# A change to a kernel

A Trainium2 kernel in raw Bass. Each change is traced through the code before it is run; then its result is given, and at the end why.

## The inputs

The reference program's inputs, by name, type and shape:

~~~text
x: float32 [8, 256, 256]
ctx_1024: float32 [8, 120, 256]
L0_ffn_w1_w: float32 [1024, 256]
L0_ffn_w1_s: float32 [1024]
L0_ffn_w2_w: float32 [1024, 256]
L0_ffn_w2_s: float32 [1024]
L0_ffn_h1_w: float32 [1024, 1024]
L0_ffn_h1_s: float32 [1024]
L0_ffn_h2_w: float32 [1024, 1024]
L0_ffn_h2_s: float32 [1024]
L0_ffn_w3_w: float32 [256, 1024]
L0_ffn_w3_s: float32 [256]
~~~

## The kernel

This version passes the check below. Parts that the changes do not touch are left out, as marked.

~~~python
import concourse.bass as bass
from concourse import mybir
from contextlib import ExitStack
NB = 8
TB = 256
D = 256
S = 120
F = 1024
NT = 4
TT = 512
NC = 2
EPS = 1e-5
NP = 7
ORDER = {0: (0, 5, 1, 2, 3, 4, 6), 1: (0, 1, 2, 3, 4, 5, 6)}
FRESH = {0: (0, 1), 1: (0, 1, 5)}
BLOCK = {0: 0, 5: 1, 6: 3}
STORED = {2: 0, 3: 1, 4: 2, 1: 3}
FILLED = {(0, 0): 0, (0, 1): 28, (0, 2): 56, (1, 0): 72, (1, 1): 100, (1, 2): 128, (2, 0): 144}
ENTRIES = {(0, 0): 0, (0, 1): 7, (0, 2): 14, (1, 0): 15, (1, 1): 22, (1, 2): 29}
RING = 8
WRING = 3
TURN = ((4, 5, 6, 7, 0, 1), (6, 7, 0, 1, 4, 5))
TURN0 = (6, 7, 0, 1, 4, 5)
FIRST = (0, 1, 4, 5)
SETS = ((6, 7, 0, 1), (2, 3, 4, 5))
SPIN = (18, 1, 1, 2)
def xattn_ffn(nc, x, ctx_tok, ctx_feat, w12, h1, h2, w3, cols, s3, out):
    f32, f32r, u16, i32 = mybir.dt.float32, mybir.dt.float32r, mybir.dt.uint16, mybir.dt.int32
    bf16 = mybir.dt.bfloat16
    ALU, ACT = mybir.AluOpType, mybir.ActivationFunctionType
    AX = mybir.AxisListType
    ctx = ExitStack()
    with ctx:
        def sb(name, shape, dt, where=ctx):
            return where.enter_context(nc.sbuf_tensor(name, shape, dt))
        def sem(name):
            return ctx.enter_context(nc.semaphore(name))
        ident = sb("ident", [128, 128], f32)
# ... lines 39 to 61 left out
            gX = sb("gX", [128, 2, TB], f32, early)
            gSL = sb("gSL", [128, TB], f32, early)
            gA = sb("gA", [128, 8, TB], f32, early)
            gB = sb("gB", [128, 8, TB], f32, early)
            gy = sb("gy", [128, 2, D], f32, early)
        xs = sb("xs", [128, 16, D], f32)
        H = [sb("H0", [128, 8, 2, TT], f32), sb("H1", [128, 8, 2, TT], f32)]
        TR = sb("TR", [128, RING, 2, TT], f32r)
        WR = [sb(f"WR{i}", [128, 4 * 512], f32r) for i in range(WRING)]
        W12 = sb("W12", [128, 2, 2, 2, 512], f32r)
        X = sb("X", [128, 2, 2, 2, TT], f32r)
        SLY = sb("SLY", [128, 4, TT], f32)
        SL, Y = SLY[:, 0:2, :], SLY[:, 2:4, :]
        ct = sb("ct", [128, 2, 2, D], f32)
        cf = sb("cf", [128, 2, 2, 2, S], f32)
        xn = [sb(f"xn{i}", [128, 2, 2, D], f32) for i in range(2)]
        xt = sb("xt", [128, 2, 2, TB], f32)
        gl = sb("gl", [S, 2, TB], f32)
        hh = sb("hh", [S, 2, TB], f32)
        st = sb("st", [128, 2, 4, 2, 9], f32)
        mv = sb("mv", [128, 2, 4, 2, 2], f32)
        rs = sb("rs", [128, 2, 4, 2], f32)
        wS = {n: nc.dram_tensor(f"blocks_{n}", [len(STORED), 128, 4, 512], bf16, kind="Internal").ap() for n in ("h1", "h2")}
        P = [ctx.enter_context(nc.psum_tensor(f"P{i}", [128, 512], f32)) for i in range(8)]
        s_x0 = [sem("s_in0a"), sem("s_in0b")]
        s_x = [sem(f"s_in{b}") for b in range(NB)]
        s_cf = [sem(f"s_cf{t}") for t in range(NT)]
        s_ct = [sem(f"s_ct{t}") for t in range(NT)]
        e_cf, e_ct = sem("e_cf"), sem("e_ct")
        s_sc, s_s3 = sem("s_sc"), sem("s_s3")
        s_w12 = [sem(f"s_w12{i}") for i in range(2)]
        s_raw = [sem(f"s_raw{i}") for i in range(4)]
        s_comb = sem("s_comb")
        s_S = [sem(f"s_S{i}") for i in range(4)]
        s_w = [sem(f"s_w{i}") for i in range(WRING)]
        s_chk = [sem(f"s_chk{i}") for i in range(4)]
        s_id, s_one, s_mh, s_eps, s_pad = sem("s_id"), sem("s_one"), sem("s_mh"), sem("s_eps"), sem("s_pad")
        s_st = [sem("s_st1"), sem("s_st2")]
        s_mv = [sem("s_mv1"), sem("s_mv2")]
        s_rs = [sem("s_rs1"), sem("s_rs2")]
        s_xn = [sem("s_xn1"), sem("s_xn2")]
        s_tr = [sem("s_tr1"), sem("s_tr2")]
        s_xt, s_gl, s_X0 = sem("s_xt"), sem("s_gl"), sem("s_X0")
        s_s, s_o = sem("s_s"), sem("s_o")
        e_mv, e_rs, e_xn, e_tr, e_xt, e_s = (sem(f"e_{n}") for n in ("mv", "rs", "xn", "tr", "xt", "s"))
        e_gl, e_h, e_o, e_x2, e_X0 = (sem(f"e_{n}") for n in ("gl", "h", "o", "x2", "X0"))
        s_h, s_x2, s_X1 = sem("s_h"), sem("s_x2"), sem("s_X1")
        s_mm1, s_sl, s_g = sem("s_mm1"), sem("s_sl"), sem("s_g")
        s_td, s_hi, s_lo, s_tf, s_pre = sem("s_td"), sem("s_hi"), sem("s_lo"), sem("s_tf"), sem("s_pre")
        s_p, s_sn, s_cd, s_ge = sem("s_p"), sem("s_sn"), sem("s_cd"), sem("s_ge")
        s_m4, s_y, s_y2, s_out = sem("s_m4"), sem("s_y"), sem("s_y2"), sem("s_out")
        s_ab, s_fl, s_fp, s_ft = sem("s_ab"), sem("s_fl"), sem("s_fp"), sem("s_ft")
        g_w, g_in, g_out = sem("g_w"), sem("g_in"), sem("g_out")
        g_st, g_mv, g_ve, g_rs, g_xn, g_tr = (sem(f"g_{n}") for n in ("st", "mv", "ve", "rs", "xn", "tr"))
        g_xt, g_s, g_gl, g_h, g_o, g_x2 = (sem(f"g_{n}") for n in ("xt", "s", "gl", "h", "o", "x2"))
        g_m, g_sl, g_A, g_B, g_C, g_m3, g_y, g_y2 = (sem(f"g_{n}") for n in ("m", "sl", "A", "B", "C", "m3", "y", "y2"))
        x_v = x.rearrange("(b p j) d -> b p j d", j=2, p=128)
        out_v = out.rearrange("(b p j) d -> b p j d", j=2, p=128)
        def side(b):
            return P[2 + b % 2]
        def piece(j):
            return P[(2, 5)[j]]
        def half_done(eng, j, early, n, late):
            if j == 0:
                eng.wait_ge(early, n)
            else:
                eng.wait_ge(late, 1)
        def gate_no(t, m, p=1):
            return 8 * p + m if t == 0 else 8 + 8 * t + m
        def bank1(t, i, p=1):
            return P[(TURN0 if (t, p) == (0, 0) else TURN[t % 2])[i % 6]]
        def tokens1(t, p):
            return slice(p * TB, (p + 1) * TB) if t == 0 else slice(0, TT)
        def nth(L, s):
            return ORDER[L].index(s)
        def fill(c, L, s, kk):
            return FILLED[c, L] + 4 * nth(L, s) + kk
        def fill4(c, half, k):
            return FILLED[c, 2] + 8 * (1 - half) + k
        def source(c, L):
            return H[(c + L) % 2]
        def target(c, L):
            return H[(c + L + 1) % 2]
        def layer_no(c, L):
            return 2 * c + L
        def bank(c, L, s, m):
            if L == 0 and s in (0, 5):
                return P[FIRST[m]]
            return P[SETS[(s + L) % 2][m]]
        def entry(c, L, s):
            return ENTRIES[c, L] + nth(L, s)
        def product_done(eng, c, L, s, m):
            if m < 3:
                eng.wait_ge(s_p, 3 * (7 * layer_no(c, L) + nth(L, s)) + m + 1)
            else:
                eng.wait_ge(s_tf, fill(c, L, s, 3) + 1)
        def consumed(eng, t, i, p=1):
            eng.wait_ge((s_sl, s_g)[i % 2], gate_no(t, i // 2, p) + 1)
        def consumed_last(eng, t, n):
            consumed(eng, t, max(i for i in range(16) if TURN[t % 2][i % 6] == n))
        KEPT = {0: 0, 1: 4, 2: 8}
        ADDED = {(0, 0): 0, (0, 1): 8, (1, 0): 20, (1, 1): 28}
        TOTAL = {(0, 1): 0, (1, 1): 4, (0, 0): 8}
        def kept(eng, c, L, s, m):
            eng.wait_ge(s_sn, 12 * layer_no(c, L) + KEPT[s] + m + 1)
        def added(eng, c, L, blk, m):
            eng.wait_ge(s_cd, ADDED[c, L] + TOTAL[blk] + m + 1)
        def weights_in(eng, r):
            eng.wait_ge(s_w[r % WRING], 16 * (r // WRING + 1))
        GELU = ({(0, 0): 0, (0, 1): 4, (1, 1): 8, (1, 0): 12}, {(0, 1): 0, (1, 1): 4, (0, 0): 8, (1, 0): 12})
        def gelu_done(eng, c, L, k, half):
            eng.wait_ge(s_ge, 16 * (2 * c + L) + GELU[L][k // 4, half] + k % 4 + 1)
        def source_ready(eng, c, L, k, half):
            if L == 0:
                eng.wait_ge(s_g, gate_no(2 * c + half, k) + 1)
            else:
                gelu_done(eng, c, 0, k, half)
        PLAIN = {0: (0, 0), 3: (1, 1), 5: (1, 0)}
        SUMS = {1: ((0, 1), (0, 0), (0, 0), 0), 2: ((1, 1), (0, 0), (0, 0), 4), 6: ((1, 0), (0, 0), (0, 0), 8),
                4: ((1, 1), (0, 1), (0, 1), 12)}
        def tile(buf, block, kk):
            return buf[:, 4 * block[0] + kk, block[1], :]
        PAIRS = ((0, 0), (0, 1), (1, 1), (1, 0))
        def raw(p):
            L, a = PAIRS[p]
            return H[L][:, 4 * a:4 * a + 4, 1, :].bitcast(bf16)
        def raw_left(eng, p):
            eng.wait_ge(s_S[p], 16)
        def operand(c, L, s, kk):
            return tile(source(c, L), PLAIN[s] if s in PLAIN else SUMS[s][2], kk)
        TESTS = 22
        BESIDE = {(0, 0, 2): (0,), (0, 0, 6): (1, 2), (0, 1, 0): (3,), (0, 1, 1): (4,), (0, 1, 2): (5,),
# ... lines 194 to 197 left out
        def beside(c, L, s):
            return BESIDE.get((c, L, s), ())
        def tested(i):
            if i < 9:
                n = 2 + i % 2
            elif i < 13:
                n = 1 - i % 2
            else:
                n = (2, 3, 0, 1)[(i - 13) % 4]
            if n >= 2:
                return (SL, Y)[n - 2].rearrange("p a t -> p (a t)")
            return (xn[0], xt)[n][:, :, :, :].rearrange("p a b d -> p (a b d)")
        def reuse(eng, r):
            c, L = max(at for at, n in ENTRIES.items() if n <= r)
            if L < 2:
                eng.wait_ge(s_tf, FILLED[c, L] + 4 * (r - ENTRIES[c, L]) + 4)
            else:
                eng.wait_ge(s_tf, FILLED[c + 1, 0])
        block = ctx.enter_context(nc.Block())
        @block.sync
        def _(eng):
            def load_x(b):
                eng.dma_start(xs[:, 2 * b:2 * b + 2, :], x_v[b]).then_inc(s_x[b], 16)
            def load_cf(t):
                if t >= 2:
                    eng.wait_ge(s_s, 2 * (t - 1))
                eng.dma_start(cf[:, t % 2, :, :, :], ctx_feat[:, t, :, :, :]).then_inc(s_cf[t], 16)
            def load_ct(t):
                if t >= 2:
                    eng.wait_ge(s_o, 2 * (t - 1))
                eng.dma_start(ct[:, t % 2, :, :], ctx_tok[:, 2 * t:2 * t + 2, :]).then_inc(s_ct[t], 16)
            def sums_out(p):
                eng.wait_ge(s_comb, 4 * (p + 1))
                L, a = PAIRS[p]
                dst = wS[("h1", "h2")[L]][:, :, 2 * a:2 * a + 2, :].rearrange("s p k o -> p s (k o)")
                eng.dma_start(dst, raw(p)).then_inc(s_S[p], 16)
            def load_check(i):
                if i in (0, 1, 13, 14):
                    eng.wait_ge(s_g, gate_no(1 if i < 2 else 3, 7) + 1)
                elif i in (9, 10):
                    eng.wait_ge(s_s, 8)
                elif i < 13:
                    eng.wait_ge(s_fl, i - 1)
                else:
                    eng.wait_ge(s_fl, i - 3)
                if i < 4:
                    eng.dma_start(tested(i), w12[:, i // 2, i % 2, :, :].rearrange("p k o -> p (k o)")).then_inc(s_chk[i % 4], 16)
                elif i < 6:
                    eng.dma_start(tested(i).rearrange("p (k o) -> p k o", k=4), w3[:, 4 * (i - 4):4 * (i - 3), :]).then_inc(s_chk[i % 4], 16)
                else:
                    k, blks = divmod((i - 6) % 8, 2)
                    eng.dma_start(tested(i).rearrange("p (k o) -> p k o", k=2),
                                  (h1, h2)[(i - 6) // 8][:, k, 2 * blks:2 * blks + 2, :]).then_inc(s_chk[i % 4], 16)
            for j in range(2):
                eng.dma_start(xs[:, j, :], x_v[0, :, j, :]).then_inc(s_x0[j], 16)
            eng.dma_start(cf[:, 0, 0, :, :], ctx_feat[:, 0, 0, :, :]).then_inc(e_cf, 16)
            load_x(1)
            eng.dma_start(ct[:, 0, 0, :], ctx_tok[:, 0, :]).then_inc(e_ct, 16)
            eng.dma_start(cf[:, 0, 1, :, :], ctx_feat[:, 0, 1, :, :]).then_inc(s_cf[0], 16)
            eng.dma_start(ct[:, 0, 1, :], ctx_tok[:, 1, :]).then_inc(s_ct[0], 16)
            load_x(2)
            eng.dma_start(sc[:, :], cols).then_inc(s_sc, 16)
            eng.wait_ge(s_w12[0], 16)
            load_x(3)
            eng.wait_ge(s_w12[1], 16)
            load_cf(1)
            load_ct(1)
            load_x(4)
            load_x(5)
            load_cf(2)
            load_ct(2)
            sums_out(0)
            load_x(6)
            load_x(7)
            sums_out(1)
            load_cf(3)
            load_ct(3)
            sums_out(2)
            sums_out(3)
            eng.dma_start(s3b[:, :], s3.broadcast_to([128, D])).then_inc(s_s3, 16)
            for i in range(9):
                load_check(i)
            for q in range(4):
                eng.wait_ge(s_y2, q + 1)
                b = (2, 3, 0, 1)[q]
                eng.dma_start(out_v[b], xs[:, 2 * b:2 * b + 2, :]).then_inc(s_out, 16)
            for i in range(9, TESTS):
                load_check(i)
            for q in range(2):
                eng.wait_ge(s_y2, 4 + q + 1)
                eng.dma_start(out_v[6 + q], xs[:, 12 + 2 * q:14 + 2 * q, :]).then_inc(s_out, 16)
            for j in range(4):
                eng.wait_ge(s_y2, 6 + j + 1)
                eng.dma_start(out_v[4 + j // 2, :, j % 2, :], xs[:, 8 + j, :]).then_inc(s_out, 16)
            eng.wait_ge(s_ft, 1)
            v = eng.value_load(ft[0:1, 0:1].bitcast(i32))
            with eng.If(v != 0):
                eng.wait_ge(s_out, 16 * (NB + 2))
                for v_, n in enumerate(("w1", "w2")):
                    for i in range(2):
                        eng.dma_start(gw[n][:, :, i * 512:(i + 1) * 512], w12[:, i, v_, :, :]).then_inc(g_w, 16)
                for n, w in (("h1", h1), ("h2", h2), ("w3", w3)):
                    eng.dma_start(gw[n][:], w).then_inc(g_w, 16)
                for b in range(NB):
                    if b:
                        eng.wait_ge(g_out, 16 * b)
                    eng.dma_start(gx[:, :, :], x_v[b]).then_inc(g_in, 16)
                    eng.dma_start(gcf[:, :, :], ctx_feat[:, b // 2, b % 2, :, :]).then_inc(g_in, 16)
                    eng.dma_start(gct[:, :], ctx_tok[0:S, b, :]).then_inc(g_in, 16)
                    eng.wait_ge(g_y2, b + 1)
# ... lines 308 to 311 left out
        def _(eng):
            eng.memset(mhalf[:, :], -0.5).then_inc(s_mh, 1)
            eng.memset(ident[:, :], 0.0).then_inc(s_id, 1)
            eng.wait_ge(s_id, 1)
            eng.affine_select(out=ident[:, :], in_=ident[:, :], compare_op=ALU.not_equal, fill=1.0,
                              base=0, pattern=[[-1, 128]], channel_multiplier=1).then_inc(s_id, 1)
            eng.memset(ones[:, :], 1.0).then_inc(s_one, 1)
            eng.wait_ge(s_mh, 1)
            def rstd(norm, b):
                eng.wait_ge(s_mv[norm], b + 1)
                eng.tensor_tensor(rs[:, norm, b % 4, :], mv[:, norm, b % 4, :, 1], mhalf[:, :], ALU.pow).then_inc(s_rs[norm], 1)
            def rstd_half(norm, j):
                half_done(eng, j, e_mv, norm + 1, s_mv[norm])
                eng.tensor_tensor(rs[:, norm, 0, j:j + 1], mv[:, norm, 0, j, 1:2], mhalf[:, 0:1],
                                  ALU.pow).then_inc(e_rs if j == 0 else s_rs[norm], 1)
            def load_w12(i):
                eng.dma_start(W12[:, i, :, :, :], w12[:, i, :, :, :]).then_inc(s_w12[i], 16)
            def place(r):
                return WR[r % WRING][:, :]
            def load_block(r, w, blk):
                if r >= WRING:
                    reuse(eng, r - WRING)
                eng.dma_start(place(r).rearrange("p (k o) -> p k o", k=4), w[:, :, blk, :]).then_inc(s_w[r % WRING], 16)
            def load_w(c, L, s):
                load_block(entry(c, L, s), (h1, h2)[L], BLOCK[s])
            def load_w3(c):
                r = ENTRIES[c, 2]
                reuse(eng, r - WRING)
                eng.dma_start(place(r).rearrange("p (k o) -> p k o", k=8), w3).then_inc(s_w[r % WRING], 16)
            def load_raw(p):
                L, a = PAIRS[p]
                for k in range(2):
                    eng.dma_start(raw(p)[:, :, k * 512:(k + 1) * 512], (h1, h2)[L][:, 2 * a + k, :, :]).then_inc(s_raw[p], 16)
            def load_sum(c, L, s):
                r = entry(c, L, s)
                if r >= WRING:
                    reuse(eng, r - WRING)
                for p in range(4):
                    if PAIRS[p][0] == L:
                        eng.wait_ge(s_S[p], 16)
                eng.dma_start(place(r), wS[("h1", "h2")[L]][STORED[s]].rearrange("p k o -> p (k o)")).then_inc(s_w[r % WRING], 16)
            rstd_half(0, 0)
            rstd_half(0, 1)
            for i in range(2):
                load_w12(i)
            rstd(0, 1)
            eng.wait_ge(s_rs[0], 2)
            eng.tensor_scalar(xn[0][:, 1, 0, :], xs[:, 2, :], mv[:, 0, 1, 0, 0:1], rs[:, 0, 1, 0:1],
                              ALU.subtract, ALU.mult).then_inc(e_xn, 1)
            rstd_half(1, 0)
            rstd_half(1, 1)
            rstd(1, 1)
            load_w(0, 0, 0)
# ... lines 365 to 414 left out
        def _(eng):
            def magnitude(i):
                eng.wait_ge(s_chk[i % 4], 16 * (i // 4 + 1))
                eng.activation(tested(i), tested(i), ACT.Abs).then_inc(s_ab, 1)
            def table(func):
                eng.activation(spare[:, :], mhalf[:, :], func)
            def copy_t(b):
                eng.wait_ge(s_tr[0], b + 1)
                if b >= 2:
                    eng.wait_ge(s_s, b - 1)
                eng.activation(xt[:, b % 2, :, :], side(b)[:, :].rearrange("p (c t) -> p c t", c=2),
                               ACT.Copy).then_inc(s_xt, 1)
            def act_s(b):
                eng.wait_ge(s_s, b + 1)
                if b >= 2:
                    eng.wait_ge(s_h, b - 1)
                eng.activation(gl[:, b % 2, :], side(b)[0:S, 0:TB], ACT.Gelu_apprx_tanh).then_inc(s_gl, 1)
            def first(b):
                t = b // 2
                eng.wait_ge(s_tr[1], b + 1)
                if t >= 2 and b % 2 == 0:
                    eng.wait_ge(s_mm1, 16 * t)
                eng.activation(X[:, t % 2, 0, :, (b % 2) * TB:(b % 2 + 1) * TB],
                               side(b)[:, :].rearrange("p (c t) -> p c t", c=2), ACT.Copy).then_inc(s_X0, 1)
            def copy_half(j):
                half_done(eng, j, e_tr, 1, s_tr[0])
                eng.activation(xt[:, 0, :, j * 128:(j + 1) * 128], piece(j)[:, 0:TB].rearrange("p (c t) -> p c t", c=2),
                               ACT.Copy).then_inc(e_xt if j == 0 else s_xt, 1)
            def act_half(j):
                half_done(eng, j, e_s, 1, s_s)
                eng.activation(gl[:, 0, j * 128:(j + 1) * 128], piece(j)[0:S, 0:128],
                               ACT.Gelu_apprx_tanh).then_inc(e_gl if j == 0 else s_gl, 1)
            def first_half(j):
                half_done(eng, j, e_tr, 2, s_tr[1])
                eng.activation(X[:, 0, 0, :, j * 128:(j + 1) * 128], piece(j)[:, 0:TB].rearrange("p (c t) -> p c t", c=2),
                               ACT.Copy).then_inc(e_X0 if j == 0 else s_X0, 1)
            def silu(t, m, p=1):
                g = gate_no(t, m, p)
                eng.wait_ge(s_mm1, 2 * g + 1)
                if g >= 2:
                    eng.wait_ge(s_g, g - 1)
                if (t, m) == (2, 0):
                    eng.wait_ge(s_fl, 9)
                at = tokens1(t, p)
                eng.activation(SL[:, g % 2, at], bank1(t, 2 * m, p)[:, at], ACT.Silu, scale=sc[:, m:m + 1]).then_inc(s_sl, 1)
            def hi(c, L, s, kk):
                f = fill(c, L, s, kk)
                if s in PLAIN:
                    source_ready(eng, c, L, 4 * PLAIN[s][0] + kk, PLAIN[s][1])
                else:
                    eng.wait_ge(s_td, 16 * layer_no(c, L) + SUMS[s][3] + kk + 1)
                if f >= RING:
                    eng.wait_ge(s_tf, f - RING + 1)
                eng.activation(TR[:, f % RING, 0, :], operand(c, L, s, kk), ACT.Copy).then_inc(s_hi, 1)
            def hi4(c, half, k):
                f = fill4(c, half, k)
                gelu_done(eng, c, 1, k, half)
                eng.wait_ge(s_tf, f - RING + 1)
                eng.activation(TR[:, f % RING, 0, :], target(c, 1)[:, k, half, :], ACT.Copy).then_inc(s_hi, 1)
            def snap(c, L, s, m):
                to = ({0: (1, 0), 1: (1, 1), 2: (0, 1)}, {0: (0, 0), 1: (1, 0), 2: (0, 1)})[L][s]
                product_done(eng, c, L, s, m)
                if (c, L, s) in ((0, 0, 1), (0, 0, 2)):
                    raw_left(eng, s + 1)
                eng.activation(tile(target(c, L), to, m), bank(c, L, s, m)[:, :], ACT.Copy).then_inc(s_sn, 1)
            def put_back(c, m):
                consumed_last(eng, 2 * c + 1, SETS[0][m])
                eng.activation(bank(c, 0, 2, m)[:, :], tile(target(c, 0), (1, 0), m), ACT.Copy).then_inc(s_pre, 1)
# ... lines 483 to 568 left out
                    if t % 2 == 1 and 3 <= m <= 6:
                        hi(t // 2, 0, 1, m - 3)
                    if (t, m) in BESIDE1:
                        magnitude(BESIDE1[t, m])
            table(ACT.Gelu_apprx_tanh)
            copy_half(0)
            copy_half(1)
            act_half(0)
            act_half(1)
            copy_t(1)
            act_s(1)
            first_half(0)
            first_half(1)
            table(ACT.Silu)
            eng.wait_ge(s_sc, 16)
            layer1(0)
            early_products(0)
            layer1(1)
            late_products(0)
# ... lines 588 to 614 left out
            with eng.If(v != 0):
                for b in range(NB):
                    eng.wait_ge(g_tr, 2 * b + 1)
                    eng.activation(gxt[:, :, :], P[0][:, :].rearrange("p (c t) -> p c t", c=2), ACT.Copy).then_inc(g_xt, 1)
                    eng.wait_ge(g_s, b + 1)
                    eng.activation(ggl[:, :], P[1][0:S, 0:TB], ACT.Gelu_apprx_tanh).then_inc(g_gl, 1)
                    eng.wait_ge(g_tr, 2 * b + 2)
                    eng.activation(gX[:, :, :], P[0][:, :].rearrange("p (c t) -> p c t", c=2), ACT.Copy).then_inc(g_xt, 1)
# ... lines 623 to 631 left out
        def _(eng):
            def stats(norm, b):
                spread(norm, b)
                gather(norm, b)
            def spread(norm, b):
                if norm == 0:
                    eng.wait_ge(s_x[b], 16)
                for j in range(2):
                    eng.bn_stats(st[:, norm, b % 4, j, 0:6], xs[:, 2 * b + j, :]).then_inc(s_st[norm], 1)
            def gather(norm, b):
                eng.wait_ge(s_st[norm], 2 * b + 2)
                for j in range(2):
                    last = eng.bn_aggr(mv[:, norm, b % 4, j, :], st[:, norm, b % 4, j, :])
                last.then_inc(s_mv[norm], 1)
            def scale(norm, b):
                if b >= 2:
                    eng.wait_ge(s_tr[norm], b - 1)
                eng.wait_ge(s_mv[norm], b + 1)
                eng.wait_ge(s_rs[norm], b + 1)
                for j in range(1 if (norm, b) == (0, 1) else 0, 2):
                    eng.tensor_scalar(xn[norm][:, b % 2, j, :], xs[:, 2 * b + j, :], mv[:, norm, b % 4, j, 0:1],
                                      rs[:, norm, b % 4, j:j + 1], ALU.subtract, ALU.mult).then_inc(s_xn[norm], 1)
            def stats_half(j):
                eng.wait_ge(s_x0[j], 16)
                eng.bn_stats(st[:, 0, 0, j, 0:6], xs[:, j, :]).then_inc(s_st[0], 1)
                eng.wait_ge(s_st[0], j + 1)
                eng.bn_aggr(mv[:, 0, 0, j, :], st[:, 0, 0, j, :]).then_inc(e_mv if j == 0 else s_mv[0], 1)
            def spread_half(j):
                half_done(eng, j, e_x2, 1, s_x2)
                eng.bn_stats(st[:, 1, 0, j, 0:6], xs[:, j, :]).then_inc(s_st[1], 1)
            def gather_half(j):
                eng.wait_ge(s_st[1], j + 1)
                eng.bn_aggr(mv[:, 1, 0, j, :], st[:, 1, 0, j, :]).then_inc(e_mv if j == 0 else s_mv[1], 1)
            def scale_half(norm, j):
                half_done(eng, j, e_mv, norm + 1, s_mv[norm])
                half_done(eng, j, e_rs, norm + 1, s_rs[norm])
                eng.tensor_scalar(xn[norm][:, 0, j, :], xs[:, j, :], mv[:, norm, 0, j, 0:1], rs[:, norm, 0, j:j + 1],
                                  ALU.subtract, ALU.mult).then_inc(s_xn[norm], 1)
            def gate_half(j):
                half_done(eng, j, e_gl, 1, s_gl)
                at = slice(j * 128, (j + 1) * 128)
                eng.tensor_tensor(hh[:, 0, at], piece(j)[0:S, 0:128], gl[:, 0, at],
                                  ALU.mult).then_inc(e_h if j == 0 else s_h, 1)
            def add_half(j):
                half_done(eng, j, e_o, 1, s_o)
                done = e_x2 if j == 0 else s_x2
                eng.tensor_tensor(xs[:, j, :], piece(j)[:, 0:D], xs[:, j, :], ALU.add).then_inc(done, 1)
            def second_half(j):
                half_done(eng, j, e_X0, 1, s_X0)
                at = slice(j * 128, (j + 1) * 128)
                last = eng.tensor_tensor(X[:, 0, 1, :, at], piece(j)[:, 0:TB].rearrange("p (c t) -> p c t", c=2),
                                         X[:, 0, 0, :, at].bitcast(f32), ALU.subtract)
                if j == 1:
                    last.then_inc(s_X1, 1)
            def gate(b):
                eng.wait_ge(s_gl, b + 1)
                if b >= 2:
                    eng.wait_ge(s_o, b - 1)
                eng.tensor_tensor(hh[:, b % 2, :], side(b)[0:S, 0:TB], gl[:, b % 2, :], ALU.mult).then_inc(s_h, 1)
            def resid(b):
                add_in(b)
                stats(1, b)
            def add_in(b):
                eng.wait_ge(s_o, b + 1)
                r = xs[:, 2 * b:2 * b + 2, :]
                eng.tensor_tensor(r, side(b)[:, :].rearrange("p (j d) -> p j d", j=2), r, ALU.add).then_inc(s_x2, 1)
                eng.wait_ge(s_x2, b + 1)
            def second(b):
                t = b // 2
                eng.wait_ge(s_X0, b + 1)
                at = slice((b % 2) * TB, (b % 2 + 1) * TB)
                eng.tensor_tensor(X[:, t % 2, 1, :, at], side(b)[:, :].rearrange("p (c t) -> p c t", c=2),
                                  X[:, t % 2, 0, :, at].bitcast(f32), ALU.subtract).then_inc(s_X1, 1)
            def both(t, m, p=1):
# ... lines 706 to 711 left out
                eng.scalar_tensor_tensor(out=source(t // 2, 0)[:, m, t % 2, at], in0=bank1(t, 2 * m + 1, p)[:, at],
                                         scalar=sc[:, 8 + m:9 + m], in1=SL[:, g % 2, at],
                                         op0=ALU.mult, op1=ALU.mult).then_inc(s_g, 1)
            def add(c, L, s, kk):
                one, two, to, at = SUMS[s]
# ... lines 717 to 728 left out
                if s == 4:
                    eng.wait_ge(s_td, n + kk + 1)
                eng.tensor_tensor(tile(src, to, kk), tile(src, one, kk), tile(src, two, kk), ALU.subtract).then_inc(s_td, 1)
            def lo(c, L, s, kk):
                f = fill(c, L, s, kk)
                eng.wait_ge(s_hi, f + 1)
                eng.tensor_tensor(TR[:, f % RING, 1, :], operand(c, L, s, kk), TR[:, f % RING, 0, :].bitcast(f32),
                                  ALU.subtract).then_inc(s_lo, 1)
            def lo4(c, half, k):
                f = fill4(c, half, k)
                eng.wait_ge(s_hi, f + 1)
                eng.tensor_tensor(TR[:, f % RING, 1, :], target(c, 1)[:, k, half, :], TR[:, f % RING, 0, :].bitcast(f32),
                                  ALU.subtract).then_inc(s_lo, 1)
            def total(c, L, blk, m):
                to = tile(target(c, L), blk, m)
                s = {(0, 1): 3, (1, 1): 4, (0, 0): 5}[blk]
                other = tile(target(c, L), (1, 0), m) if L == 1 and blk == (1, 1) else to
                product_done(eng, c, L, s, m)
                kept(eng, c, L, {(0, 1): 2, (1, 1): 1, (0, 0): 0}[blk], m)
                eng.tensor_tensor(to, bank(c, L, s, m)[:, :], other, ALU.add).then_inc(s_cd, 1)
            def test(i):
                eng.wait_ge(s_ab, i + 1)
                a = tested(i)
                eng.scalar_tensor_tensor(out=a, in0=a, scalar=1.0, in1=a, op0=ALU.is_ge, op1=ALU.not_equal,
                                         accum_out=fl[:, i:i + 1]).then_inc(s_fl, 1)
            def add_up(c, L, s):
                add(c, L, s, 0)
                add(c, L, s, 1)
                lo(c, L, s, 0)
                add(c, L, s, 2)
                lo(c, L, s, 1)
                add(c, L, s, 3)
                lo(c, L, s, 2)
                lo(c, L, s, 3)
# ... lines 763 to 865 left out
            def final(j):
                eng.wait_ge(s_m4, 3 + j + 1)
                at = slice((j % 2) * D, (j % 2 + 1) * D)
                eng.tensor_tensor(Y[:, j // 2, at], P[(SETS[0] + SETS[1])[2 + j]][:, 0:D], s3b[:, :], ALU.mult).then_inc(s_y, 1)
                eng.wait_ge(s_y, 6 + j + 1)
                eng.tensor_tensor(xs[:, 8 + j, :], Y[:, j // 2, at], xs[:, 8 + j, :], ALU.add).then_inc(s_y2, 1)
# ... lines 872 to 969 left out
            with eng.If(v != 0):
                for b in range(NB):
                    eng.wait_ge(g_in, 48 * (b + 1))
                    for norm in range(2):
# ... lines 974 to 986 left out
                        for j in range(2):
                            eng.tensor_scalar(gxn[:, j, :], gx[:, j, :], gmv[:, j, 0:1], grs[:, j:j + 1],
                                              ALU.subtract, ALU.mult).then_inc(g_xn, 1)
                        if norm == 0:
                            eng.wait_ge(g_gl, b + 1)
                            eng.tensor_tensor(ghh[:, :], P[1][0:S, 0:TB], ggl[:, :], ALU.mult).then_inc(g_h, 1)
                    for m in range(8):
                        eng.wait_ge(g_sl, 8 * b + m + 1)
                        eng.scalar_tensor_tensor(out=gA[:, m, :], in0=P[4][:, 0:TB], scalar=sc[:, 8 + m:9 + m], in1=gSL[:, :],
                                                 op0=ALU.mult, op1=ALU.mult).then_inc(g_A, 1)
                    eng.wait_ge(g_m3, b + 1)
                    for j in range(2):
                        eng.tensor_tensor(gy[:, j, :], P[5][:, j * D:(j + 1) * D], s3b[:, :], ALU.mult).then_inc(g_y, 1)
                    eng.wait_ge(g_y, 2 * b + 2)
                    eng.tensor_tensor(gx[:, :, :], gy[:, :, :], gx[:, :, :], ALU.add).then_inc(g_y2, 1)
        @block.tensor
        def _(eng):
            def turn(norm, b):
                if norm == 0 and b >= 2:
                    eng.wait_ge(s_X1, b - 1)
                if norm == 0 and b in (4, 5):
                    gelu_done(eng, 0, 1, b, 0)
                for j in range(2):
                    if (norm, b, j) == (0, 1, 0):
                        eng.wait_ge(e_xn, 1)
                    else:
                        eng.wait_ge(s_xn[norm], 2 * b + j + (0 if norm == 0 and b >= 1 else 1))
                    for c in range(2):
                        out_ = eng.transpose(side(b)[:, c * TB + j * 128:c * TB + (j + 1) * 128],
                                             xn[norm][:, b % 2, j, c * 128:(c + 1) * 128], ident[:, :])
                out_.then_inc(s_tr[norm], 1)
            def score(b):
                eng.wait_ge(s_cf[b // 2], 16)
                eng.wait_ge(s_xt, b + 1)
                for c in range(2):
                    out_ = eng.matmul(side(b)[0:S, 0:TB], cf[:, (b // 2) % 2, b % 2, c, :], xt[:, b % 2, c, :],
                                      start=(c == 0), stop=(c == 1))
                out_.then_inc(s_s, 1)
            def weigh(b):
                eng.wait_ge(s_ct[b // 2], 16)
                eng.wait_ge(s_h, b + 1)
                for j in range(2):
                    out_ = eng.matmul(side(b)[:, j * D:(j + 1) * D], hh[:, b % 2, j * 128:(j + 1) * 128],
                                      ct[0:S, (b // 2) % 2, b % 2, :], start=True, stop=True)
                out_.then_inc(s_o, 1)
            def first_free(t, i, p=1):
                c = t // 2
                if i >= 6:
                    consumed(eng, t, i - 6, p)
                elif (t, p) == (0, 1):
                    consumed(eng, 0, 10 + i, 0)
                elif t % 2 == 1:
                    if i < 2:
                        consumed(eng, t - 1, 14 + i)
                    else:
                        gelu_done(eng, c, 0, i - 2, 0)
                elif t == 2:
                    if i < 2:
                        gelu_done(eng, 0, 1, 6 + i, 0)
                    else:
                        eng.wait_ge(s_y, i - 1)
            def group(t, i, p=1):
                m, v = divmod(i, 2)
                at = tokens1(t, p)
                for k in range(2):
                    for h in range(2):
                        w = W12[:, m // 4, v, k, (m % 4) * 128:(m % 4 + 1) * 128]
                        out_ = eng.matmul(bank1(t, i, p)[:, at], w, X[:, t % 2, h, k, at],
                                          start=(k == 0 and h == 0), stop=(k == 1 and h == 1))
                return out_
            def bank_free(c, L, s, m):
                if L == 0:
                    if s == 0:
                        consumed_last(eng, 2 * c, FIRST[m])
                    if s == 5:
                        kept(eng, c, 0, 0, m)
# ... lines 1063 to 1109 left out
            def layer4(c, half, k, js=range(4)):
# ... lines 1111 to 1115 left out
                for j in js:
# ... lines 1117 to 1127 left out
                    if k == 7 and (j == 1 or (c, half) == (1, 0)):
                        out_.then_inc(s_m4, 1)
                    elif j == 3:
                        out_.then_inc(s_tf, 1)
            def spin(n):
                for _ in range(n):
                    eng.matmul(P[0][:, 0:256], pad[:, 0:128], pad[:, :], start=True, stop=True)
            def attend(t, i):
                if (t, i) == (0, 2):
                    score(2)
                if (t, i) == (0, 8):
                    turn(0, 3)
                if (t, i) == (0, 14):
                    score(3)
                if t == 2 and i in (6, 8):
                    turn(0, 3 + i // 2)
                if t == 2 and i in (12, 14):
                    score(i // 2)
# ... lines 1146 to 1153 left out
                    weigh(4)
                    weigh(5)
                if (half, k) == (0, 5):
                    turn(1, 4)
                    turn(1, 5)
            def layer1(t):
                if t == 0:
                    eng.wait_ge(s_X1, 1)
                    for i in range(16):
                        if i % 8 == 0:
                            eng.wait_ge(s_w12[i // 8], 16)
                        if i >= 6:
                            consumed(eng, 0, i - 6, 0)
                        group(0, i, 0).then_inc(s_mm1, 1)
                        if i == 9:
                            turn(1, 1)
                        if i == 12:
                            turn(0, 2)
                eng.wait_ge(s_X1, 2 * t + 2)
                for i in range(16):
                    first_free(t, i)
                    group(t, i).then_inc(s_mm1, 1)
                    attend(t, i)
            def turn_half(norm, j):
                eng.wait_ge(s_xn[norm], j + 1)
                for c in range(2):
                    out_ = eng.transpose(piece(j)[:, c * 128:(c + 1) * 128], xn[norm][:, 0, j, c * 128:(c + 1) * 128], ident[:, :])
                out_.then_inc(e_tr if j == 0 else s_tr[norm], 1)
            def score_half(j):
                eng.wait_ge(e_cf, 16)
                half_done(eng, j, e_xt, 1, s_xt)
                for c in range(2):
                    out_ = eng.matmul(piece(j)[0:S, 0:128], cf[:, 0, 0, c, :], xt[:, 0, c, j * 128:(j + 1) * 128],
                                      start=(c == 0), stop=(c == 1))
                out_.then_inc(e_s if j == 0 else s_s, 1)
            def weigh_half(j):
                eng.wait_ge(e_ct, 16)
                half_done(eng, j, e_h, 1, s_h)
                eng.matmul(piece(j)[:, 0:D], hh[:, 0, j * 128:(j + 1) * 128], ct[0:S, 0, 0, :],
                           start=True, stop=True).then_inc(e_o if j == 0 else s_o, 1)
# ... lines 1194 to 1196 left out
            turn_half(0, 0)
            turn_half(0, 1)
            score_half(0)
            score_half(1)
            spin(SPIN[1])
            weigh_half(0)
            spin(SPIN[2])
            weigh_half(1)
            spin(SPIN[3])
            turn(0, 1)
            score(1)
            turn_half(1, 0)
            turn_half(1, 1)
            weigh(1)
            for c in range(NC):
                layer1(2 * c)
                product(c, 0, 0)
                product(c, 0, 5)
                layer1(2 * c + 1)
                for s in ORDER[0][2:]:
# ... lines 1217 to 1228 left out
                                layer4(c, half, k, (j,))
                    else:
                        for k in range(8):
                            layer4(c, half, k)
                            if c == 0:
                                attend4(half, k)
            eng.wait_ge(s_ft, 1)
            v = eng.value_load(ft[0:1, 0:1].bitcast(i32))
            with eng.If(v != 0):
                eng.wait_ge(g_w, 16 * 7)
                for b in range(NB):
                    def turned(norm):
                        for j in range(2):
                            eng.wait_ge(g_xn, 4 * b + 2 * norm + j + 1)
                            for c in range(2):
                                out_ = eng.transpose(P[0][:, c * TB + j * 128:c * TB + (j + 1) * 128],
                                                     gxn[:, j, c * 128:(c + 1) * 128], ident[:, :])
                        out_.then_inc(g_tr, 1)
                    turned(0)
                    eng.wait_ge(g_xt, 2 * b + 1)
                    for c in range(2):
                        out_ = eng.matmul(P[1][0:S, 0:TB], gcf[:, c, :], gxt[:, c, :], start=(c == 0), stop=(c == 1))
                    out_.then_inc(g_s, 1)
                    eng.wait_ge(g_h, b + 1)
                    for j in range(2):
                        out_ = eng.matmul(P[2][:, j * D:(j + 1) * D], ghh[:, j * 128:(j + 1) * 128], gct[:, :], start=True, stop=True)
                    out_.then_inc(g_o, 1)
                    turned(1)
                    eng.wait_ge(g_xt, 2 * b + 2)
                    for m in range(8):
                        if m:
                            eng.wait_ge(g_A, 8 * b + m)
                        for v_, n in enumerate(("w1", "w2")):
                            for k in range(2):
                                out_ = eng.matmul(P[3 + v_][:, 0:TB], gw[n][:, k, m * 128:(m + 1) * 128], gX[:, k, :],
                                                  start=(k == 0), stop=(k == 1))
                        out_.then_inc(g_m, 1)
                    for i, (n, src, ready, done) in enumerate((("h1", gA, g_A, g_B), ("h2", gB, g_B, g_C))):
                        eng.wait_ge(ready, 8 * (b + 1))
                        for m in range(8):
                            if m:
                                eng.wait_ge(done, 8 * b + m)
                            for k in range(8):
                                blk = k // 4 + 2 * (m // 4)
                                out_ = eng.matmul(P[3][:, 0:TB], gw[n][:, k % 4, blk, (m % 4) * 128:(m % 4 + 1) * 128], src[:, k, :],
                                                  start=(k == 0), stop=(k == 7))
                            out_.then_inc(g_m, 1)
                    eng.wait_ge(g_C, 8 * (b + 1))
                    for j in range(2):
                        for k in range(8):
                            out_ = eng.matmul(P[5][:, j * D:(j + 1) * D], gA[:, k, j * 128:(j + 1) * 128], gw["w3"][:, k, :],
                                              start=(k == 0), stop=(k == 7))
                    out_.then_inc(g_m3, 1)
_INS = ["x", "ctx_tok", "ctx_feat", "w12", "h1", "h2", "w3", "cols", "s3"]
def kernel(x, ctx_1024, L0_ffn_w1_w, L0_ffn_w1_s, L0_ffn_w2_w, L0_ffn_w2_s, L0_ffn_h1_w, L0_ffn_h1_s,
# ... lines 1284 to 1286 left out
    from concourse.bass_utils import run_bass_kernel_spmd
    def by_input(w):
        w = np.asarray(w)
        return w.T.reshape(-1, 128, w.shape[0]).transpose(1, 0, 2)
    def by_block(w):
        w = np.asarray(w).T.reshape(2, 4, 128, 2, 512)
        return w.transpose(2, 1, 3, 0, 4).reshape(128, 4, 4, 512)
    c = np.asarray(ctx_1024)
    arrays = {
        "x": np.asarray(x).reshape(NB * TB, D),
        "ctx_tok": np.pad(c.transpose(1, 0, 2), ((0, 128 - S), (0, 0), (0, 0))),
        "ctx_feat": c.reshape(NT, 2, S, 2, 128).transpose(4, 0, 1, 3, 2),
        "w12": np.stack([by_input(w).reshape(128, 2, 2, 512) for w in (L0_ffn_w1_w, L0_ffn_w2_w)], axis=1).transpose(0, 3, 1, 2, 4),
        "h1": by_block(L0_ffn_h1_w), "h2": by_block(L0_ffn_h2_w),
        "w3": by_input(L0_ffn_w3_w),
        "cols": np.concatenate([np.asarray(s).reshape(8, 128).T for s in
                                (L0_ffn_w1_s, L0_ffn_w2_s, L0_ffn_h1_s, L0_ffn_h2_s)], axis=1),
        "s3": np.asarray(L0_ffn_w3_s).reshape(1, D),
    }
    nc = bacc.Bacc("TRN2", target_bir_lowering=False, num_devices=1)
    given, args = {}, []
    for name in _INS:
        a = np.ascontiguousarray(arrays[name])
        given[f"in_{name}"] = a
        args.append(nc.dram_tensor(f"in_{name}", a.shape, mybir.dt.from_np(a.dtype), kind="ExternalInput").ap())
    args.append(nc.dram_tensor("out", (NB * TB, D), mybir.dt.float32, kind="ExternalOutput").ap())
# ... lines 1313 to 1316 left out
~~~

## The check

Each version is built for the chip and then run in the instruction-level simulator with its race detector on. The run must end, and the outputs must be finite and agree with the reference within bounds. A version can fail by a data race, a semaphore race, a deadlock, NaN or inf, wrong values, a read of memory that it has not written, or a refusal by the build. The simulator fills memory that was never written with NaN and refuses most reads of bytes that still belong to an earlier tile.

## Change 1, to the kernel above

~~~diff
--- before.py
+++ after.py
@@ -68,7 +68,7 @@
         H = [sb("H0", [128, 8, 2, TT], f32), sb("H1", [128, 8, 2, TT], f32)]
         TR = sb("TR", [128, RING, 2, TT], f32r)
         WR = [sb(f"WR{i}", [128, 4 * 512], f32r) for i in range(WRING)]
-        W12 = sb("W12", [128, 2, 2, 2, 512], f32r)
+        W12 = sb("W12", [128, 4, 2, 2, 256], f32r)
         X = sb("X", [128, 2, 2, 2, TT], f32r)
         SLY = sb("SLY", [128, 4, TT], f32)
         SL, Y = SLY[:, 0:2, :], SLY[:, 2:4, :]
@@ -89,7 +89,7 @@
         s_ct = [sem(f"s_ct{t}") for t in range(NT)]
         e_cf, e_ct = sem("e_cf"), sem("e_ct")
         s_sc, s_s3 = sem("s_sc"), sem("s_s3")
-        s_w12 = [sem(f"s_w12{i}") for i in range(2)]
+        s_w12 = [sem(f"s_w12{i}") for i in range(3)]
         s_raw = [sem(f"s_raw{i}") for i in range(4)]
         s_comb = sem("s_comb")
         s_S = [sem(f"s_S{i}") for i in range(4)]
@@ -105,6 +105,7 @@
         s_s, s_o = sem("s_s"), sem("s_o")
         e_mv, e_rs, e_xn, e_tr, e_xt, e_s = (sem(f"e_{n}") for n in ("mv", "rs", "xn", "tr", "xt", "s"))
         e_gl, e_h, e_o, e_x2, e_X0 = (sem(f"e_{n}") for n in ("gl", "h", "o", "x2", "X0"))
+        f_tr, f_xt = sem("f_tr"), sem("f_xt")
         s_h, s_x2, s_X1 = sem("s_h"), sem("s_x2"), sem("s_X1")
         s_mm1, s_sl, s_g = sem("s_mm1"), sem("s_sl"), sem("s_g")
         s_td, s_hi, s_lo, s_tf, s_pre = sem("s_td"), sem("s_hi"), sem("s_lo"), sem("s_tf"), sem("s_pre")
@@ -121,6 +122,8 @@
             return P[2 + b % 2]
         def piece(j):
             return P[(2, 5)[j]]
+        def scores_second():
+            return P[4][0:S, 0:TB]
         def half_done(eng, j, early, n, late):
             if j == 0:
                 eng.wait_ge(early, n)
@@ -241,7 +244,7 @@
                 else:
                     eng.wait_ge(s_fl, i - 3)
                 if i < 4:
-                    eng.dma_start(tested(i), w12[:, i // 2, i % 2, :, :].rearrange("p k o -> p (k o)")).then_inc(s_chk[i % 4], 16)
+                    eng.dma_start(tested(i), w12[:, i, :, :, :].rearrange("p v k o -> p (v k o)")).then_inc(s_chk[i % 4], 16)
                 elif i < 6:
                     eng.dma_start(tested(i).rearrange("p (k o) -> p k o", k=4), w3[:, 4 * (i - 4):4 * (i - 3), :]).then_inc(s_chk[i % 4], 16)
                 else:
@@ -255,25 +258,24 @@
             eng.dma_start(ct[:, 0, 0, :], ctx_tok[:, 0, :]).then_inc(e_ct, 16)
             eng.dma_start(cf[:, 0, 1, :, :], ctx_feat[:, 0, 1, :, :]).then_inc(s_cf[0], 16)
             eng.dma_start(ct[:, 0, 1, :], ctx_tok[:, 1, :]).then_inc(s_ct[0], 16)
-            load_x(2)
             eng.dma_start(sc[:, :], cols).then_inc(s_sc, 16)
             eng.wait_ge(s_w12[0], 16)
+            load_x(2)
+            eng.wait_ge(s_w12[1], 16)
             load_x(3)
-            eng.wait_ge(s_w12[1], 16)
+            eng.wait_ge(s_w12[2], 16)
             load_cf(1)
             load_ct(1)
             load_x(4)
             load_x(5)
             load_cf(2)
             load_ct(2)
-            sums_out(0)
+            for p in range(4):
+                sums_out(p)
             load_x(6)
             load_x(7)
-            sums_out(1)
             load_cf(3)
             load_ct(3)
-            sums_out(2)
-            sums_out(3)
             eng.dma_start(s3b[:, :], s3.broadcast_to([128, D])).then_inc(s_s3, 16)
             for i in range(9):
                 load_check(i)
@@ -294,8 +296,8 @@
             with eng.If(v != 0):
                 eng.wait_ge(s_out, 16 * (NB + 2))
                 for v_, n in enumerate(("w1", "w2")):
-                    for i in range(2):
-                        eng.dma_start(gw[n][:, :, i * 512:(i + 1) * 512], w12[:, i, v_, :, :]).then_inc(g_w, 16)
+                    for i in range(4):
+                        eng.dma_start(gw[n][:, :, i * 256:(i + 1) * 256], w12[:, i, v_, :, :]).then_inc(g_w, 16)
                 for n, w in (("h1", h1), ("h2", h2), ("w3", w3)):
                     eng.dma_start(gw[n][:], w).then_inc(g_w, 16)
                 for b in range(NB):
@@ -325,7 +327,8 @@
                 eng.tensor_tensor(rs[:, norm, 0, j:j + 1], mv[:, norm, 0, j, 1:2], mhalf[:, 0:1],
                                   ALU.pow).then_inc(e_rs if j == 0 else s_rs[norm], 1)
             def load_w12(i):
-                eng.dma_start(W12[:, i, :, :, :], w12[:, i, :, :, :]).then_inc(s_w12[i], 16)
+                q = slice(i, i + 1) if i < 2 else slice(2, 4)
+                eng.dma_start(W12[:, q, :, :, :], w12[:, q, :, :, :]).then_inc(s_w12[i], 16)
             def place(r):
                 return WR[r % WRING][:, :]
             def load_block(r, w, blk):
@@ -352,7 +355,7 @@
                 eng.dma_start(place(r), wS[("h1", "h2")[L]][STORED[s]].rearrange("p k o -> p (k o)")).then_inc(s_w[r % WRING], 16)
             rstd_half(0, 0)
             rstd_half(0, 1)
-            for i in range(2):
+            for i in range(3):
                 load_w12(i)
             rstd(0, 1)
             eng.wait_ge(s_rs[0], 2)
@@ -424,11 +427,19 @@
                     eng.wait_ge(s_s, b - 1)
                 eng.activation(xt[:, b % 2, :, :], side(b)[:, :].rearrange("p (c t) -> p c t", c=2),
                                ACT.Copy).then_inc(s_xt, 1)
+            def copy_second():
+                for c in range(2):
+                    if c == 0:
+                        eng.wait_ge(f_tr, 1)
+                    else:
+                        eng.wait_ge(s_tr[0], 2)
+                    eng.activation(xt[:, 1, c, :], side(1)[:, c * TB:(c + 1) * TB], ACT.Copy).then_inc(f_xt if c == 0 else s_xt, 1)
             def act_s(b):
                 eng.wait_ge(s_s, b + 1)
                 if b >= 2:
                     eng.wait_ge(s_h, b - 1)
-                eng.activation(gl[:, b % 2, :], side(b)[0:S, 0:TB], ACT.Gelu_apprx_tanh).then_inc(s_gl, 1)
+                src = scores_second() if b == 1 else side(b)[0:S, 0:TB]
+                eng.activation(gl[:, b % 2, :], src, ACT.Gelu_apprx_tanh).then_inc(s_gl, 1)
             def first(b):
                 t = b // 2
                 eng.wait_ge(s_tr[1], b + 1)
@@ -575,7 +586,7 @@
             copy_half(1)
             act_half(0)
             act_half(1)
-            copy_t(1)
+            copy_second()
             act_s(1)
             first_half(0)
             first_half(1)
@@ -687,7 +698,8 @@
                 eng.wait_ge(s_gl, b + 1)
                 if b >= 2:
                     eng.wait_ge(s_o, b - 1)
-                eng.tensor_tensor(hh[:, b % 2, :], side(b)[0:S, 0:TB], gl[:, b % 2, :], ALU.mult).then_inc(s_h, 1)
+                src = scores_second() if b == 1 else side(b)[0:S, 0:TB]
+                eng.tensor_tensor(hh[:, b % 2, :], src, gl[:, b % 2, :], ALU.mult).then_inc(s_h, 1)
             def resid(b):
                 add_in(b)
                 stats(1, b)
@@ -1007,10 +1019,7 @@
                 if norm == 0 and b in (4, 5):
                     gelu_done(eng, 0, 1, b, 0)
                 for j in range(2):
-                    if (norm, b, j) == (0, 1, 0):
-                        eng.wait_ge(e_xn, 1)
-                    else:
-                        eng.wait_ge(s_xn[norm], 2 * b + j + (0 if norm == 0 and b >= 1 else 1))
+                    eng.wait_ge(s_xn[norm], 2 * b + j + (0 if norm == 0 else 1))
                     for c in range(2):
                         out_ = eng.transpose(side(b)[:, c * TB + j * 128:c * TB + (j + 1) * 128],
                                              xn[norm][:, b % 2, j, c * 128:(c + 1) * 128], ident[:, :])
@@ -1050,7 +1059,7 @@
                 at = tokens1(t, p)
                 for k in range(2):
                     for h in range(2):
-                        w = W12[:, m // 4, v, k, (m % 4) * 128:(m % 4 + 1) * 128]
+                        w = W12[:, m // 2, v, k, (m % 2) * 128:(m % 2 + 1) * 128]
                         out_ = eng.matmul(bank1(t, i, p)[:, at], w, X[:, t % 2, h, k, at],
                                           start=(k == 0 and h == 0), stop=(k == 1 and h == 1))
                 return out_
@@ -1160,8 +1169,8 @@
                 if t == 0:
                     eng.wait_ge(s_X1, 1)
                     for i in range(16):
-                        if i % 8 == 0:
-                            eng.wait_ge(s_w12[i // 8], 16)
+                        if i in (0, 4, 8):
+                            eng.wait_ge(s_w12[i // 4], 16)
                         if i >= 6:
                             consumed(eng, 0, i - 6, 0)
                         group(0, i, 0).then_inc(s_mm1, 1)
@@ -1174,6 +1183,23 @@
                     first_free(t, i)
                     group(t, i).then_inc(s_mm1, 1)
                     attend(t, i)
+            def turn_second():
+                eng.wait_ge(e_xn, 1)
+                eng.wait_ge(s_xn[0], 3)
+                for c in range(2):
+                    for j in range(2):
+                        out_ = eng.transpose(side(1)[:, c * TB + j * 128:c * TB + (j + 1) * 128],
+                                             xn[0][:, 1, j, c * 128:(c + 1) * 128], ident[:, :])
+                    out_.then_inc(f_tr if c == 0 else s_tr[0], 1)
+            def score_second():
+                eng.wait_ge(s_cf[0], 16)
+                for c in range(2):
+                    if c == 0:
+                        eng.wait_ge(f_xt, 1)
+                    else:
+                        eng.wait_ge(s_xt, 2)
+                    out_ = eng.matmul(scores_second(), cf[:, 0, 1, c, :], xt[:, 1, c, :], start=(c == 0), stop=(c == 1))
+                out_.then_inc(s_s, 1)
             def turn_half(norm, j):
                 eng.wait_ge(s_xn[norm], j + 1)
                 for c in range(2):
@@ -1203,8 +1229,8 @@
             spin(SPIN[2])
             weigh_half(1)
             spin(SPIN[3])
-            turn(0, 1)
-            score(1)
+            turn_second()
+            score_second()
             turn_half(1, 0)
             turn_half(1, 1)
             weigh(1)
@@ -1235,7 +1261,7 @@
             eng.wait_ge(s_ft, 1)
             v = eng.value_load(ft[0:1, 0:1].bitcast(i32))
             with eng.If(v != 0):
-                eng.wait_ge(g_w, 16 * 7)
+                eng.wait_ge(g_w, 16 * 11)
                 for b in range(NB):
                     def turned(norm):
                         for j in range(2):
@@ -1296,7 +1322,7 @@
         "x": np.asarray(x).reshape(NB * TB, D),
         "ctx_tok": np.pad(c.transpose(1, 0, 2), ((0, 128 - S), (0, 0), (0, 0))),
         "ctx_feat": c.reshape(NT, 2, S, 2, 128).transpose(4, 0, 1, 3, 2),
-        "w12": np.stack([by_input(w).reshape(128, 2, 2, 512) for w in (L0_ffn_w1_w, L0_ffn_w2_w)], axis=1).transpose(0, 3, 1, 2, 4),
+        "w12": np.stack([by_input(w).reshape(128, 2, 4, 256) for w in (L0_ffn_w1_w, L0_ffn_w2_w)], axis=1).transpose(0, 3, 1, 2, 4),
         "h1": by_block(L0_ffn_h1_w), "h2": by_block(L0_ffn_h2_w),
         "w3": by_input(L0_ffn_w3_w),
         "cols": np.concatenate([np.asarray(s).reshape(8, 128).T for s in
~~~

### Trace

1. Hunks in order.
- `W12` becomes `[128, 4, 2, 2, 256]`, still 4096 elements a partition.
- `s_w12` has 3 semaphores; `f_tr` and `f_xt` are new.
- `scores_second()` is `P[4][0:S, 0:TB]`.
- `load_check`, i < 4, reads `w12[:, i]` whole.
- Sync order: `load_x(2)` follows `s_w12[0]`, `load_x(3)` follows `s_w12[1]`; all `sums_out` precede `load_x(6)`.
- Fallback: 8 loads of w12 on `g_w`.
- `load_w12`: slices 0, 1 and 2:4, three calls.
- Scalar `copy_second` replaces `copy_t(1)`; `act_s(1)` and Vector `gate(1)` read `P[4]`.
- `turn` loses the `e_xn` branch.
- `group` indexes `W12[:, m // 2, v, k, (m % 2) * 128...]`; `layer1(0)` waits at i = 0, 4, 8.
- Tensor `turn_second` and `score_second` replace `turn(0, 1)` and `score(1)`.
- `g_w` wait becomes `16 * 11`; the host reshape of w12 changes.

2. Does the w12 layout agree? `by_input(w)` is [128, 2, 1024]; the reshape gives [p, k, q, 256], the stack [p, v, k, q, o], and `transpose(0, 3, 1, 2, 4)` gives [p, q, v, k, o], the shape of `W12`. For m = 0, 5, 7 `group` reads q = 0, 2, 3 with column offsets 0, 128, 128, so output columns 0, 640, 896, equal to 128·m. The layout is consistent.

3. Are the weights waited for? i = 0..3 uses m = 0, 1, q = 0, under `s_w12[0]`; i = 4..7 uses q = 1, under `s_w12[1]`; i = 8..15 uses q = 2, 3, under `s_w12[2]`. Each semaphore has one DMA and a wait of 16. `load_check` moves 2·2·256 = 1024 elements into `tested(i)`, 2·512 = 1024. In the fallback 2·4 + 3 = 11 DMAs match `16 * 11`.

4. Can the sync reorder hang? `sums_out(p)` waits `s_comb >= 4 * (p + 1)`, and `load_x(6)`, `load_x(7)` now come after p = 3. A cycle needs the increments of `s_comb` to stand behind a wait on `s_x[6]`. They are in `combine`, which is left out, so this is not decided here. The `load_w12` calls precede `rstd(0, 1)` on GpSimd and need nothing from `load_x(2)`.

5. The simplified wait in `turn`. For norm 0 it is now called with b ≥ 2, where the old value was `2 * b + j` as well; for norm 1 it stays `2 * b + j + 1`. In `turn_second`, `s_xn[0]` counts two `scale_half` increments and one from `scale(0, 1)` with j = 1, so 3 covers `xn[0][:, 1, 1]`; `e_xn` covers `xn[0][:, 1, 0]`. Both inputs are written before the first transpose.

6. Counts on `s_tr[0]`, `s_xt`, `s_s`. `turn_half(0, 1)` gives `s_tr[0]` = 1 and `turn_second` c = 1 gives 2. `copy_half(1)` gives `s_xt` = 1 and `copy_second` c = 1 gives 2. `score_half(1)` gives `s_s` = 1 and `score_second` gives 2. Later waits of `b + 1` see the same totals as before.

7. `P[3]`, which is `side(1)`, run by hand.
- Tensor, c = 0: transposes into columns 0:128 and 128:256; the second carries `then_inc(f_tr, 1)`.
- Tensor, c = 1: transposes into columns 256:384 and 384:512, no wait before them; the second raises `s_tr[0]` to 2.
- Scalar, c = 0: `eng.wait_ge(f_tr, 1)`, then reads `side(1)[:, 0:256]`.
- Scalar, c = 1: `eng.wait_ge(s_tr[0], 2)`, then reads columns 256:512.

Is the Scalar read of c = 0 ordered against the Tensor writes of c = 1? `P[3]` is `[128, 512]` fp32, 2 KiB a partition, one bank, and both accesses cover all 128 partitions, so all four quadrants. The only waits in `turn_second` are `e_xn` and `s_xn[0]`, ahead of the loop; `f_xt` is first waited in `score_second`, after the c = 1 transposes. The Scalar read waits for `f_tr` only. Scalar's earlier waits (`s_s >= 1` in `act_half(1)`) concern earlier Tensor instructions. No edge exists in either direction. The Trainium skill, page "PSUM — Partial Sum Buffer", states that a TensorE write and a ScalarE read in one bank and quadrant collide even on disjoint columns, and that guarding must be by bank and quadrant, not by address. The removed `copy_t(1)` waited `s_tr[0] >= 2`, after all four transposes, and that wait went with it for the first half. This is an unordered pair in one PSUM bank, present on every schedule, because `f_tr` covers only the c = 0 transposes and no wait orders the next transposes against Scalar's read.

8. Later use of `P[3]`. `weigh(1)` overwrites it after `s_h >= 2`. That follows `gate(1)`, `s_gl >= 2`, `act_s(1)`, `s_s >= 2`, `score_second`, and `s_xt >= 2`. The c = 0 copy is covered through `f_xt`. This chain orders both reads before the overwrite.

9. `P[4]` as score bank. `score_second` writes it with `start=(c == 0)`; between the two matmuls Tensor issues nothing else. `act_s(1)` reads after `s_s >= 2`, and `gate(1)` after `s_gl >= 2`, so Scalar and Vector take turns. Who writes `P[4]` next? `bank1(0, 4, 0)` is `TURN0[4]` = 4, in `layer1(0)`, after `weigh(1)` has waited `s_h >= 2` on the same queue. Both readers have finished by then. `spin` uses `P[0]`, and `piece` uses `P[2]` and `P[5]`; lines 1194 to 1196 are left out.

10. `xt[:, 1, c, :]`. Written by `copy_second` per c, read by the matmul of the same c after `f_xt` or `s_xt >= 2`. While the c = 0 matmul reads `xt[:, 1, 0]`, Scalar writes `xt[:, 1, 1]`: different SBUF bytes, and the matmul output is `P[4]` while Scalar reads `P[3]`. Shapes are [128, 256] on both sides, and the operands are legal for their engines.

11. Weighing. Layout, counts, `P[4]` and `xt` close on printed lines. The sync reorder depends on an unseen `combine` and is at most a possibility, later in the run. The fault of step 7 is certain in structure and comes in the prologue: Scalar's read of `P[3]` columns 0:256 is unordered against the transposes into columns 256:512 of the same bank. The forecast is a data race of the PSUM bank conflict kind; a pass would need the detector to compare bytes only.

Verdict before the run: it fails with a data race (chance of passing: 14 in 100).

### Result

The version failed with a data race.

~~~text
PsumBankConflict: PSUM bank conflict (core 0): Activation READ(P3) and the earlier PE WRITE(P3) both use PSUM bank 3, partitions 0-31, and nothing orders them: the earlier instruction is PE instruction #36 and engine Activation is only synchronized with PE instructions through #34.
Prior Instruction I-3337 :  PE Matmult out=[dt.float32@P3_set+384:[[512, 128], [1, 128]]] in=[dt.float32@ident_set:[[128, 128], [1, 128]], dt.float32@xn0_set+896:[[1024, 128], [1, 128]]] start_tensor_calc=True stop_tensor_calc=True is_transpose=True tile_size=(128, 128) tile_position=(0, 0)  update:S[s_tr1]++1
Current Instruction I-451 : ACT Activation wait:S[f_tr]>=1 out=[dt.float32@xt_set+512:[[1024, 128], [1, 256]]] in=[dt.float32@P3_set:[[512, 128], [1, 256]], 0, 1, 0] func=ActivationFunctionType.Copy  update:S[f_xt]++1
~~~

## Trying a fix

Step 7 found this: I-451 is the c = 0 copy released by `f_tr` after PE #34, and I-3337, PE #36, is the last c = 1 transpose, at `P3` column 384. To let Scalar's first copy still overlap the c = 1 transposes, the halves need separate banks; `P[1]` is unused by the printed prologue.

~~~diff
--- before.py
+++ after.py
@@ -125,4 +125,6 @@
         def scores_second():
             return P[4][0:S, 0:TB]
+        def turned_second(c):
+            return P[(3, 1)[c]]
         def half_done(eng, j, early, n, late):
             if j == 0:
@@ -434,5 +436,5 @@
                     else:
                         eng.wait_ge(s_tr[0], 2)
-                    eng.activation(xt[:, 1, c, :], side(1)[:, c * TB:(c + 1) * TB], ACT.Copy).then_inc(f_xt if c == 0 else s_xt, 1)
+                    eng.activation(xt[:, 1, c, :], turned_second(c)[:, 0:TB], ACT.Copy).then_inc(f_xt if c == 0 else s_xt, 1)
             def act_s(b):
                 eng.wait_ge(s_s, b + 1)
@@ -1189,5 +1191,5 @@
                 for c in range(2):
                     for j in range(2):
-                        out_ = eng.transpose(side(1)[:, c * TB + j * 128:c * TB + (j + 1) * 128],
+                        out_ = eng.transpose(turned_second(c)[:, j * 128:(j + 1) * 128],
                                              xn[0][:, 1, j, c * 128:(c + 1) * 128], ident[:, :])
                     out_.then_inc(f_tr if c == 0 else s_tr[0], 1)
~~~

The first copy reads `P[3]` while the c = 1 transposes write `P[1]`, so no bank is shared. `score_second` waits for `f_xt` and for `s_xt` at 2 before `weigh(1)` rewrites `P[3]` and `layer1(0)` rewrites `P[1]` as `TURN0[3]`. All counts stay. The remaining risks are an unseen early use of `P[1]` and the sync reorder around the left-out `combine`; both look unlikely, so a pass is expected. Chance of passing: 86 in 100.

The patched version passed the check.

The run confirms the cause: with the c = 1 transposes in `P[1]` the check passes. The patch cures the fault, adds no wait, and keeps the overlap of Scalar's first copy with the second pair of transposes, at the price of one more bank in the prologue. The try left the omitted lines open, early uses of `P[1]` and `combine` among them; the check found no conflict or hang there. The patched version was not run on a chip.

## Why change 1 failed

The rule that decides the case is in the Trainium skill, page "PSUM — Partial Sum Buffer": two engines that access one bank and quadrant at the same time collide, even on disjoint columns. Before the change `copy_t(1)` waited for `s_tr[0]` to reach 2, after all four transposes. By the same page, where the two accesses of the failing version overlap in time, a chip raises `PSUM_COLLISION` and the colliding read can return wrong data (not run on a chip).

The trace in hindsight. Step 7 decided it, and it holds. Step 4 is too narrow where it says that a cycle needs a wait on `s_x[6]`: a wait on `s_x[7]`, `s_cf[3]` or `s_ct[3]` ahead of the increments of `s_comb` could close one too, because `load_x(7)`, `load_cf(3)` and `load_ct(3)` also move behind further `sums_out` calls. It left the sync reorder open because `combine` is left out; the patched version keeps the reorder and passes, so the reorder does not hang in the check. Step 9 rested partly on omitted lines ahead of `turn_half(0, 0)`; the scores stay in `P[4]` in the patched version, and the check raised nothing against that. Step 11 allowed that the detector might compare bytes only: the message shows that it compares bank and partitions.

To carry over. When one wait on a group of TensorE writes is split so that another engine accesses the first part early, check whether the remaining writes land, with nothing to order them against that access, in the same PSUM bank and quadrant; disjoint columns do not separate them.
